# A change to a kernel

A Trainium2 kernel in raw Bass. Each change is traced through the code before it is run; then its result is given, and at the end why.

## The kernel

This version passes the check below. Parts that the changes do not touch are left out, as marked.

~~~python
from contextlib import ExitStack
import concourse.bass as bass
from concourse import mybir
F32 = mybir.dt.float32
F16 = mybir.dt.float16
BF16 = mybir.dt.bfloat16
ALU = mybir.AluOpType
ACT = mybir.ActivationFunctionType
AX_X = mybir.AxisListType.X
B, NTOK, C = 4, 512, 288
NT = NTOK // 128
NK, KC = 3, 96
# ... lines 13 to 16 left out
H, D = 16, 18
NL = 3
FF = 4 * C
NF = FF // 128
NE = 4
WS = 256.0
EPS = 1e-6
FREE = 1
def free_at_start(eng, *sems):
    for sem in sems:
        eng.sem_inc(sem, FREE)
class Order:
    def __init__(self, eng, sem, start=0):
        self.eng, self.sem, self.n = eng, sem, start
    def __call__(self, ins):
        self.n = self.n + 1
        ins.then_inc(self.sem, 1)
# ... lines 34 to 39 stand in the diff
        def sb(name, shape, dt=F32):
            return ctx.enter_context(nc.sbuf_tensor(name, shape, dt))
        def sem(name):
            return nc.alloc_semaphore(name)
# ... lines 44 to 54 left out
        nrm = sb("norm", [KC, 1])
# ... lines 56 to 70 left out
        U = sb("u_factor", [KC, NK, D0])
# ... lines 72 to 81 left out
        A = sb("skew", [D0, 2, B, D0])
# ... lines 83 to 98 left out
        bank = [ctx.enter_context(nc.psum_tensor(f"bank{i}", [128, 512], F32)) for i in range(8)]
        psq, psr = bank[0], bank[1]
# ... lines 101 to 107 stand in the diff
        s_skp, s_sv, s_up = sem("skew_products"), sem("skew_values_ready"), sem("skew_moved")
        s_upT, s_n1p = sem("upper_transposed"), sem("norm_products")
        s_abs, s_hp, s_h = sem("abs_ready"), sem("horner_product"), sem("horner_ready")
# ... lines 111 to 122 left out
        IJ = [(v, c) for v in range(6) for c in range(NK)]
# ... lines 124 to 150 left out
        def _(pool):
# ... lines 152 to 169 left out
            with pool.Fori(0, D0) as k:
                pool.wait_ge(s_sc, k + 1)
                pool.tensor_tensor(nrm[:], n2[:, 0:1], root[:], ALU.pow).then_inc(s_norm, 1)
                pool.wait_ge(s_vt, k + 1)
# ... lines 174 to 179 stand in the diff
            act.activation(e1[:], cT[:], ACT.Exp, scale=-1.0).then_inc(s_e1, 1)
        @block.tensor
        def _(pe):
            free_at_start(pe, s_xt, s_zp, s_dp)
            pe.wait_ge(s_sT, 1)
            pe.wait_ge(s_w, 16)
# ... lines 186 to 441 left out
HD_ROWS = [6 * D, 5 * D, 5 * D]
QK_OFF = [0, 6 * D, 11 * D]
NPARTS = NK * (2 * NK + 1)
NTRI = 6
PRODUCTS = [(0, 0), (0, 1), (0, 2), (1, 0), (1, 1), (2, 0)]
KS_ROWS = len(PRODUCTS) * D
LEAD = 6
SPLITS = [(0, 0), (1, 0), (0, 1)]
# ... lines 450 to 458 left out
def attention_half(nc, io, T, l):
    X, ident, mods = T["x"], T["ident"], T["mods"]
    with nc.cleanup_on_exit(), ExitStack() as ctx:
        def sb(name, shape, dt=F32):
            return ctx.enter_context(nc.sbuf_tensor(f"a{l}_{name}", shape, dt))
        def ps(name, shape=(128, 512)):
# ... lines 465 to 471 stand in the diff
        st6 = sb("ln_stats", [128, NT, 6])
        mv = sb("ln_mean_var", [128, NT, 2])
        ve = sb("ln_var_eps", [128, NT])
        rstd = sb("ln_rstd", [128, NT])
        xn = sb("normalized", [128, NT, C])
        hT = sb("h_parts", [KC, 2, NK, NTOK], F16)
# ... lines 478 to 481 left out
        V = sb("v_with_ones", [128, NT, H, 32])
        QS = sb("q_stack", [128, 2, H, NTOK], BF16)
        KS = sb("k_stack", [128, 2, H, NTOK], BF16)
# ... lines 485 to 489 left out
        on = sb("o_normalized", [128, 2, C])
# ... lines 491 to 503 stand in the diff
        s_st, s_str = sem("st_written"), sem("st_read")
# ... lines 505 to 510 stand in the diff
        ATT_ST, ATT_MM, ATT_DD = 4 * H, 4 * H, 1 + 4
        PROJ_MM, PROJ_DD = 2 * NT, NT
        TURN_ST, TURN_MM, TURN_DD = QKV_ST + ATT_ST, ATT_MM + PROJ_MM, QKV_DD + ATT_DD + PROJ_DD
# ... lines 514 to 519 stand in the diff
            def stacks(i):
# ... lines 521 to 523 left out
                for s in range(NTRI):
                    n = min(3, H - 3 * s)
                    for side, S in ((1, KS), (0, QS)):
                        for r, pq in enumerate(PRODUCTS):
                            sp.dma_start(S[r * D:(r + 1) * D, one(i % 2), 3 * s:3 * s + n, :].squeeze(1),
                                         PT3[s * D:(s + 1) * D, side, 0:n, pq[side], :]).then_inc(s_stk[s], 16)
            sp.wait_ge(s_set, 3)
            stacks(0)
# ... lines 532 to 564 stand in the diff
            pool.wait_ge(s_md, 16 * 4 * B)
        @block.scalar
        def _(act):
            free_at_start(act, s_oT, s_str)
            def qkv(i, st):
                act.wait_ge(s_small, 48)
# ... lines 571 to 577 left out
                for n in range(6):
                    side, c = 1 - n // NK, n % NK
                    M = HD_ROWS[c]
# ... lines 581 to 588 left out
            def attend(i, st):
                for U in range(16):
                    for hd in range(4):
                        act.wait_ge(s_av, FREE + 16 * i + max(0, U - 1))
                        act.wait_ge(s_st, st.n + 1)
                        act.activation(E[:, U % 2, hd, :], st.bank[:], ACT.Exp, scale=float(D) ** -0.5).then_inc(s_str, 1)
                        st.k += 1
                    if U % 4 == 1 and U > 1:
                        o_group(i, U // 4 - 1)
                o_group(i, 3)
# ... lines 599 to 612 left out
        def _(pe):
# ... lines 614 to 628 left out
            def qk_tile(i, n, st):
                pe.wait_ge(s_h, NK * (i + 1))
                pe.wait_ge(s_str, FREE + st.n - 1)
                side, c = 1 - n // NK, n % NK
                to = side * C + QK_OFF[c]
# ... lines 634 to 641 left out
            def by_token(i, t, mm):
                pe.wait_ge(s_oT, FREE + 4 * (i + 1))
                pe.wait_ge(s_mmr, FREE + mm.n - 1)
                for g in range(4):
                    tr = pe.transpose(mm.bank[:, g * 128:(g + 1) * 128], oT[:, g, t * 128:(t + 1) * 128], ident[:])
                tr.then_inc(s_mm, 1)
                mm.k += 1
            def by_channel(i, t, mm):
                pe.wait_ge(s_O, NT * i + t + 1)
                pe.wait_ge(s_mmr, FREE + mm.n - 1)
                for c in range(NK):
                    tr = pe.transpose(mm.bank[0:KC, c * 128:(c + 1) * 128], on[:, t % 2, c * KC:(c + 1) * KC], ident[:])
                tr.then_inc(s_mm, 1)
                mm.k += 1
            def proj_tile(i, t, dd):
                pe.wait_ge(s_oh, NT * i + t + 1)
                pe.wait_ge(s_ddr, FREE + dd.n - 1)
                dense(dd.bank[:, 0:C], lambda k, a, w: oP[:, t % 2, a, k, :], lambda k, a, w: W[:, w, k, 3 * C:4 * C], s_dd)
                dd.k += 1
# ... lines 661 to 672 left out
            def attend(i, st, mm, dd, last):
# ... lines 674 to 682 left out
                for U in range(17):
# ... lines 684 to 686 left out
                    for hd in range(4):
# ... lines 688 to 698 left out
                        if U > 0:
# ... lines 700 to 702 left out
                            pe.wait_ge(s_str, FREE + st0 + 4 * (U - 1) + hd + 1)
                            m = pe.matmul(av[g1 % 2][32 * hd:32 * hd + 32, :], V[:, j1, 4 * g1 + hd, :],
                                          E[:, (U - 1) % 2, hd, :], start=(j1 == 0), stop=(j1 == 3))
                        if hd == 2 and U < 16 and (hm - 1) % 4 == 3 and (hm - 1 < H or not last):
                            transpose_maxima((hm - 1) // 4, mm.n - (3 if more else 0), dd)
# ... lines 708 to 737 stand in the diff
# ... lines 738 to 754 left out
        def _(dve):
            free_at_start(dve, s_mmr, s_ddr)
# ... lines 757 to 779 stand in the diff
                dve.sem_inc(s_go, 1)
                for t in range(NT):
                    dve.bn_aggr(mv[:, t, :], st6[:, t, :]).then_inc(s_dve, 1)
                link.pass_by(NT)
                dve.wait_ge(s_dve, link.n)
                dve.tensor_scalar_add(ve[:], mv[:, :, 1:2].squeeze(2), EPS).then_inc(s_var, 1)
            def normalize(i):
                dve.wait_ge(s_rstd, i + 1)
                for t in range(NT):
                    dve.tensor_scalar(xn[:, t, :], X[:, one(i * NT + t), :].squeeze(1), mv[:, t, 0:1], rstd[:, t:t + 1],
                                      ALU.subtract, ALU.mult).then_inc(s_xn, 1)
            def modulated(link, i, st, dd):
                for n, c in enumerate((0, 1, 2)):
                    src = v32[0:KC, c // 2, :]
                    if c == 1:
                        src = rest[0:KC, :]
# ... lines 796 to 804 left out
            def qk_split(link, i, n, st):
                side, c = 1 - n // NK, n % NK
                M = HD_ROWS[c]
                src = v32[0:M, n % 2, :]
# ... lines 809 to 826 left out
            def maxima_row(i, g, dd):
                dve.wait_ge(s_dd, dd.n + 1)
# ... lines 829 to 831 left out
# ... lines 832 to 843 stand in the diff
                        if hd == 2 and (hm - 1) % 4 == 3 and (hm - 1 < H or not last):
                            maxima_row(i, (hm - 1) // 4, dd)
            def values_and_gate(i):
                if not first(i):
                    dve.wait_ge(s_av, FREE + 16 * i)
                dve.tensor_copy(V[:, :, :, 0:D], Vn[:]).then_inc(s_V, 1)
                dve.wait_ge(s_V, i + 1)
                dve.tensor_copy(gcol[:], mods[:, l, 2, :, one(i)].squeeze(2)).then_inc(s_g, 1)
            def o_rows(link, i, t, mm):
                o = mm.bank[:].rearrange("p (h e) -> p h e", e=32)
                dve.wait_ge(s_mm, mm.n + 1)
                link(dve.reciprocal(rs[:], o[:, :, D:D + 1].squeeze(2)))
                dve.tensor_tensor(on[:, t % 2, :].rearrange("p (h d) -> p h d", d=D), o[:, :, 0:D],
                                  rs[:].unsqueeze(2).to_broadcast([128, H, D]), ALU.mult).then_inc(s_O, 1)
                dve.wait_ge(s_O, NT * i + t + 1)
                dve.sem_inc(s_mmr, 1)
                mm.k += 1
            def o_split(link, i, t, mm):
                dve.wait_ge(s_mm, mm.n + 1)
                src = mm.bank[0:KC, 0:NK * 128].rearrange("p (c n) -> p c n", c=NK)
                split16(link, oP[:, t % 2, 0, :, :], oP[:, t % 2, 1, :, :], src).then_inc(s_oh, 1)
                dve.wait_ge(s_oh, NT * i + t + 1)
# ... lines 866 to 916 stand in the diff
            with dve.Fori(0, B - 2) as i:
# ... lines 918 to 924 stand in the diff
            mm = Uses(mx_banks, 0, BEFORE_MM + (B - 2) * TURN_MM)
            dd = Uses(dd_banks, 0, BEFORE_DD + (B - 2) * TURN_DD)
            attend(link, B - 2, mm, dd, False)
# ... lines 928 to 931 left out
def one(n):
    return slice(n, n + 1) if isinstance(n, int) else bass.ds(n, 1)
# ... lines 934 to 940 stand in the diff
        def sb(name, shape, dt=F32):
            return ctx.enter_context(nc.sbuf_tensor(f"m{l}_{name}", shape, dt))
        def ps(name):
# ... lines 944 to 952 stand in the diff
        mv = sb("ln_mean_var", [128, NT, 2])
        ve = sb("ln_var_eps", [128, NT])
        rstd = sb("ln_rstd", [128, NT])
        xn = sb("normalized", [128, NT, C])
        h32 = sb("h32", [KC, NTOK])
        hT = sb("h_parts", [KC, 2, NK, B * NTOK], F16)
        gcol = sb("gate_of_batch", [KC, NK])
        gbc = sb("gate_rows", [128, B, C])
        g32 = sb("hidden32", [128, 2, NTOK])
        Hs = sb("hidden_parts", [128, 2, 3, NTOK], F16)
        y = sb("branch", [128, C])
        wg = sb("router_w", [KC, NK, NE])
        wgs = sb("router_w_parts", [KC, 2, NK, NE], F16)
# ... lines 966 to 970 left out
        arg = sb("sigmoid_arg", [128, NT, NE])
        cw = sb("expert_weight", [128, B * NT, NE])
        hb = [ps(f"hidden{i}") for i in range(3)]
# ... lines 974 to 1037 stand in the diff
            act.wait_ge(s_small, 32 * len(passes) + (16 if routed else 0))
            def hidden(n, i):
                k = (n * B + i) * NF
                for f in range(NF):
                    act.wait_ge(s_hb, k + f + 1)
                    act.wait_ge(s_hs, FREE + k + max(0, f - 1))
                    act.activation(g32[:, f % 2, :], hb[f % 3][:], ACT.Gelu_apprx_tanh, bias=b1[:, n, f:f + 1],
                                   scale=1.0 / WS).then_inc(s_gelu, 1)
            def router(i):
                act.wait_ge(s_arg, i + 1)
                act.activation(arg[:], arg[:], ACT.Tanh).then_inc(s_th, 1)
# ... lines 1049 to 1057 stand in the diff
                    hidden(n, i)
# ... lines 1059 to 1091 stand in the diff
                    if isinstance(i, int) and i == 0 and n == 0 or not isinstance(i, int):
                        pe.wait_ge(s_w2, NF * n + f + 1)
                    pe.wait_ge(s_hs, FREE + k + f + 1)
                    if f == 0:
                        pe.wait_ge(s_ob, FREE + (n * B + i) * NT)
                    for t in range(NT):
                        for q, (a, w) in enumerate(SPLITS):
# ... lines 1099 to 1105 stand in the diff
                    for c in range(NK):
                        for a, w in SPLITS:
                            mm = pe.matmul(hb[f % 3][:], W1[n % 2][:, w, c, f * 128:(f + 1) * 128],
                                           hT[:, a, c, tokens(i, 0, NTOK)], start=(q == 0), stop=(q == 3 * NK - 1))
                            q += 1
# ... lines 1111 to 1163 stand in the diff
                            last = dve.tensor_tensor(cmp[:, :, e, lo:hi], lg[:, :, lo:hi],
                                                     lg[:, :, e:e + 1].to_broadcast([128, NT, hi - lo]), op)
                            link(last)
                link(dve.tensor_reduce(rank[:], cmp[:], AX_X, ALU.add))
                link(dve.tensor_scalar(sel[:], rank[:], 2.0, None, ALU.is_lt))
                link(dve.tensor_tensor(rank[:], lg[:], sel[:], ALU.mult))
# ... lines 1170 to 1179 stand in the diff
                    dve.wait_ge(s_out, FREE + k + max(0, f - 2))
# ... lines 1181 to 1186 stand in the diff
                    dve.scalar_tensor_tensor(y[:], ob[t][:, 0:C], 1.0 / WS, b2[:, n, :], ALU.mult, ALU.add).then_inc(s_ob, 1)
                    dve.wait_ge(s_ob, FREE + (n * B + i) * NT + t + 1)
                    g = gbc[:, one(i), :].squeeze(1)
                    if routed:
                        link(dve.scalar_tensor_tensor(y[:], y[:], cw[:, one(i * NT + t), n:n + 1].squeeze(1), g, ALU.mult, ALU.mult))
# ... lines 1192 to 1197 stand in the diff
                dve.wait_ge(s_clr, 1)
# ... lines 1199 to 1210 stand in the diff
            for n in range(1, len(passes)):
                with dve.Fori(0, B) as i:
                    mlp(Order(dve, s_dve, i * MLP + start), n, i)
                start += B * MLP
# ... lines 1215 to 1224 stand in the diff
        def sb(name, shape, dt=F32):
            return ctx.enter_context(nc.sbuf_tensor(name, shape, dt))
        T = {
            "x": sb("x_tokens", [128, B * NT, C]),
            "ident": sb("identity", [128, 128]),
# ... lines 1230 to 1235 stand in the diff
        }
        prepare_and_rotate(nc, io, T)
        for l in range(NL_RUN):
            attention_half(nc, io, T, l)
            mlp_half(nc, io, T, l)
        store(nc, T, out)
def store(nc, T, out):
    with ExitStack() as ctx:
# ... lines 1244 to 1246 left out
        def _(sp):
            for b in range(B):
                sp.dma_start(out[b].rearrange("(t p) c -> p t c", p=128), T["x"][:, b * NT:(b + 1) * NT, :]).then_inc(s_out, 16)
            sp.wait_ge(s_out, 16 * B)
def layouts(inputs):
# ... lines 1252 to 1270 left out
    mlp = [("L1_cond_W_fc1", "L1_cond_b_fc1", "L1_cond_W_fc2", "L1_cond_b_fc2", None)]
# ... lines 1272 to 1278 left out
def kernel(**inputs):
# ... lines 1280 to 1283 left out
    io = {k: nc.dram_tensor(f"in_{k}", v.shape, mybir.dt.from_np(v.dtype), kind="ExternalInput").ap()
# ... lines 1285 to 1289 left out
~~~

## The check

Each version is built for the chip and then run in the instruction-level simulator with its race detector on. The run must end, and the outputs must be finite and agree with the reference within bounds. A version can fail by a data race, a semaphore race, a deadlock, NaN or inf, wrong values, a read of memory that it has not written, or a refusal by the build. The simulator fills memory that was never written with NaN and refuses most reads of bytes that still belong to an earlier tile.

## Change 1, to the kernel above

~~~diff
--- before.py
+++ after.py
@@ -34,6 +34,39 @@
         self.eng.wait_ge(self.sem, self.n)
     def pass_by(self, count):
         self.n = self.n + count
+def split(pool, hi, lo, src, s_hi, n, s_done):
+    pool.tensor_scalar(hi, src, WS, None, ALU.mult).then_inc(s_hi, 1)
+    pool.wait_ge(s_hi, n + 1)
+    pool.scalar_tensor_tensor(lo, src, WS, hi, ALU.mult, ALU.subtract).then_inc(s_done, 1)
+def load_w1(sp, io, to, m, sem):
+    sp.dma_start(to[0:KC, :].rearrange("p (c n) -> p c n", c=NK),
+                 io[f"w1_{m}"].rearrange("(c p) n -> p c n", p=KC)).then_inc(sem, 16)
+def load_w2(sp, io, to, m, sem):
+    sp.dma_start(to[:, 0:NF * C].rearrange("p (f n) -> p f n", f=NF),
+                 io[f"w2_{m}"].rearrange("(f p) n -> p f n", p=128)).then_inc(sem, 16)
+def load_attention_weights(sp, io, T, l):
+    v = T["staging"][0:KC, 0:NK * 4 * C].rearrange("p (c n) -> p c n", c=NK)
+    sp.dma_start(v[:, :, 0:3 * C], io[f"qkv_w{l}"].rearrange("(c p) n -> p c n", p=KC)).then_inc(T["s_raw"], 16)
+    sp.dma_start(v[:, :, 3 * C:4 * C], io[f"proj_w{l}"].rearrange("(c p) n -> p c n", p=KC)).then_inc(T["s_raw"], 16)
+def split_w1(pool, raw, W1, s_hi, n, s_done):
+    view = raw[0:KC, :].rearrange("p (c n) -> p c n", c=NK)
+    split(pool, W1[:, 0, :, :], W1[:, 1, :, :], view, s_hi, n, s_done)
+def split_w2(pool, raw, W2, s_hi, n, s_done):
+    for f in range(NF):
+        split(pool, W2[:, 0, f, :], W2[:, 1, f, :], raw[:, f * C:(f + 1) * C], s_hi, n + f, s_done)
+def split_attention_weights(pool, T, s_hi, n, s_done):
+    W = T["w_att"]
+    view = T["staging"][0:KC, 0:NK * 4 * C].rearrange("p (c n) -> p c n", c=NK)
+    for k in range(NK):
+        for side in range(2):
+            heads = view[:, k, side * C:(side + 1) * C].rearrange("p (h d) -> p h d", d=D)
+            for c in range(NK):
+                to = side * C + QK_OFF[c]
+                part = lambda p: W[:, p, k, to:to + HD_ROWS[c]].rearrange("p (h d) -> p h d", d=D)
+                split(pool, part(0), part(1), heads[:, c::NK, :], s_hi, n, s_done)
+                n += 1
+        split(pool, W[:, 0, k, 2 * C:], W[:, 1, k, 2 * C:], view[:, k, 2 * C:], s_hi, n, s_done)
+        n += 1
 def prepare_and_rotate(nc, io, T):
     X, ident, mods = T["x"], T["ident"], T["mods"]
     with nc.cleanup_on_exit(), ExitStack() as ctx:
@@ -101,7 +134,7 @@
         s_p, s_x, s_c, s_w, s_b = sem("p_in"), sem("x_in"), sem("cond_in"), sem("skew_w_in"), sem("skew_b_in")
         s_ad, s_adb = sem("ada_w_in"), sem("ada_b_in")
         s_clear, s_mask = sem("masks_cleared"), sem("masks_ready")
-        s_dve = sem("dve_order")
+        s_dve, s_whi, s_wlo = sem("dve_order"), sem("weights_high"), sem("weights_split")
         s_col, s_prod, s_sc, s_norm = sem("column_ready"), sem("products_ready"), sem("norm2_ready"), sem("norm_ready")
         s_vt, s_kept, s_half = sem("vector_ready"), sem("vector_kept"), sem("half_c_ready")
         s_e1, s_sT = sem("silu_exp_ready"), sem("silu_ready")
@@ -174,6 +207,8 @@
                 pool.tensor_copy(Vn[:, :, bass.ds(k, 1)], vt[:].unsqueeze(2)).then_inc(s_kept, 1)
                 pool.wait_ge(s_half, k + 1)
                 pool.tensor_copy(crow[:, bass.ds(k, 1)], chalf[:]).then_inc(s_kept, 1)
+            pool.wait_ge(T["s_raw"], T["raw_count"])
+            split_attention_weights(pool, T, s_whi, 0, s_wlo)
         @block.scalar
         def _(act):
             act.wait_ge(s_c, 16)
@@ -465,7 +500,7 @@
             return ctx.enter_context(nc.psum_tensor(f"a{l}_{name}", list(shape), F32))
         def sem(name):
             return nc.alloc_semaphore(f"a{l}_{name}")
-        W = sb("w_parts", [KC, 2, NK, 4 * C], F16)
+        W = T["w_att"]
         qkb = sb("qk_bias", [6 * D, 2, NK])
         bv = sb("v_bias", [128, C])
         bp = sb("proj_bias", [128, C])
@@ -491,13 +526,11 @@
         oP = sb("o_parts", [KC, 2, 2, NK, 128], F16)
         gcol = sb("gate_of_batch", [KC, NK])
         gbc = sb("gate_rows", [128, C])
-        y = sb("branch", [128, C])
-        raw = T["staging"]
         st_banks = [ps(f"st{i}") for i in range(2)]
         mx_banks = [ps(f"mx{i}") for i in range(2)]
         dd_banks = [ps(f"dd{i}") for i in range(2)]
         av = [ps(f"av{i}") for i in range(2)]
-        s_small, s_whi, s_wlo, s_set = sem("biases_in"), sem("weights_high"), sem("weights_split"), sem("constants_set")
+        s_small, s_w, s_set = sem("biases_in"), sem("w1_split"), sem("constants_set")
         s_dve, s_var, s_rstd, s_xn = sem("dve_order"), sem("var_ready"), sem("rstd_ready"), sem("xn_ready")
         s_h, s_part, s_V, s_go = sem("h_ready"), sem("qk_parts_ready"), sem("v_ready"), sem("waits_taken")
         s_stk = [sem(f"stack{i}_loaded") for i in range(NTRI)]
@@ -505,6 +538,7 @@
         s_mm, s_mmr = sem("mx_written"), sem("mx_read")
         s_dd, s_ddr = sem("dd_written"), sem("dd_read")
         s_mt, s_md, s_av, s_oT = sem("max_T_ready"), sem("max_row_loaded"), sem("av_unit_done"), sem("o_T_ready")
+        s_hi = sem("w1_high")
         s_g, s_O, s_oh = sem("gate_picked"), sem("o_tokens_ready"), sem("o_parts_ready")
         block = ctx.enter_context(nc.Block())
         QKV_ST, QKV_DD = 8, 5
@@ -514,6 +548,7 @@
         BEFORE_ST, BEFORE_MM, BEFORE_DD = 2 * QKV_ST, 4 * LEAD, 2 * QKV_DD + 1
         @block.sync
         def _(sp):
+            load_w1(sp, io, T["staging"], T["mlp_of"][l][0], T["s_raw"])
             sp.dma_start(qkb[:], io[f"qk_b{l}"]).then_inc(s_small, 16)
             sp.dma_start(bv[:], io[f"qkv_b{l}"][2 * C:3 * C].partition_broadcast(128)).then_inc(s_small, 16)
             sp.dma_start(bp[:], io[f"proj_b{l}"].partition_broadcast(128)).then_inc(s_small, 16)
@@ -532,33 +567,36 @@
             stacks(1)
             with sp.Fori(0, B - 2) as i:
                 stacks(i + 2)
-            sp.wait_ge(s_wlo, NPARTS)
-            sp.dma_start(raw[0:KC, 0:NK * FF].rearrange("p (c n) -> p c n", c=NK),
-                         io[f"w1_{T['mlp_of'][l][0]}"].rearrange("(c p) n -> p c n", p=KC)).then_inc(T["s_raw"], 16)
-        attention_raw = T["raw_count"]
-        T["raw_count"] += 16
+            sp.wait_ge(s_w, 1)
+            load_w2(sp, io, T["staging"], T["mlp_of"][l][0], T["s_raw"])
+        w1_raw = T["raw_count"] + 16
+        T["raw_count"] += 32
         @block.gpsimd
         def _(pool):
-            pool.memset(KS[:], 1.0).then_inc(s_set, 1)
-            pool.memset(QS[:], 0.0).then_inc(s_set, 1)
-            pool.memset(V[:], 1.0).then_inc(s_set, 1)
-            pool.wait_ge(s_set, 3)
             def rsqrt(i):
                 pool.wait_ge(s_var, i + 1)
                 pool.tensor_tensor(rstd[:], ve[:], T["minus_half"][:], ALU.pow).then_inc(s_rstd, 1)
+            rsqrt(0)
+            for i in range(2):
+                pool.memset(KS[96:KS_ROWS + 1, i, :, :], 1.0).then_inc(s_set, 1)
+                pool.wait_ge(s_set, i + 1)
+            pool.memset(V[:], 1.0).then_inc(s_set, 1)
+            pool.wait_ge(s_set, 3)
             def max_row(i, g):
                 pool.wait_ge(s_mt, 4 * i + g + 1)
                 pool.sem_inc(s_go, 1)
                 pool.dma_start(QS[KS_ROWS:KS_ROWS + 1, one(i % 2), 4 * g:4 * g + 4, :].squeeze(1),
                                MT[:, g % 2, :]).then_inc(s_md, 16)
-            rsqrt(0)
+            rsqrt(1)
             max_row(0, 0)
-            rsqrt(1)
+            pool.wait_ge(T["s_raw"], w1_raw)
+            split_w1(pool, T["staging"], T["w1_parts"], s_hi, 0, s_w)
             with pool.Fori(0, B - 2) as i:
-                for g in (1, 2, 3):
+                for g in (1, 2):
                     max_row(i, g)
+                rsqrt(i + 2)
+                max_row(i, 3)
                 max_row(i + 1, 0)
-                rsqrt(i + 2)
             for i in (B - 2, B - 1):
                 for g in range(0 if i == B - 1 else 1, 4):
                     max_row(i, g)
@@ -708,30 +746,25 @@
                     if U > 0:
                         m.then_inc(s_av, 1)
             def between(done, new, st, mm, dd):
-                if done is not None:
-                    by_token(done, 0, mm)
-                    by_token(done, 1, mm)
                 if new is not None:
                     h_chunk(new, 0, st, s_st, s_str)
                     h_chunk(new, 1, dd, s_dd, s_ddr)
                     h_chunk(new, 2, st, s_st, s_str)
                 if done is not None:
-                    by_channel(done, 0, mm)
-                    by_token(done, 2, mm)
-                    by_channel(done, 1, mm)
-                    by_token(done, 3, mm)
+                    by_token(done, 0, mm)
+                    by_token(done, 1, mm)
                 for n in range(6):
                     if new is not None:
                         qk_tile(new, n, st)
-                    if done is not None and n < 2:
-                        proj_tile(done, n, dd)
-                        by_channel(done, n + 2, mm)
+                    if done is not None and 1 <= n < 1 + NT:
+                        proj_tile(done, n - 1, dd)
+                    if done is not None and n < NT:
+                        by_channel(done, n, mm)
+                        if n < 2:
+                            by_token(done, n + 2, mm)
                     if new is not None and n < NT:
                         v_tile(n, dd)
-                    if done is not None and 2 <= n < NT:
-                        proj_tile(done, n, dd)
             st, mm, dd = Uses(st_banks), Uses(mx_banks), Uses(dd_banks)
-            pe.wait_ge(s_wlo, NPARTS)
             between(None, 0, st, mm, dd)
             for h in range(LEAD):
                 for t in range(4):
@@ -757,23 +790,6 @@
             def split16(link, hi, lo, src):
                 link(dve.tensor_copy(hi, src))
                 return dve.tensor_tensor(lo, src, hi, ALU.subtract)
-            def split_weights():
-                dve.wait_ge(T["s_raw"], attention_raw)
-                view = raw[0:KC, 0:NK * 4 * C].rearrange("p (c n) -> p c n", c=NK)
-                parts = []
-                for k in range(NK):
-                    for side in range(2):
-                        heads = view[:, k, side * C:(side + 1) * C].rearrange("p (h d) -> p h d", d=D)
-                        for c in range(NK):
-                            to = side * C + QK_OFF[c]
-                            parts.append((heads[:, c::NK, :], lambda p, k=k, to=to, c=c:
-                                          W[:, p, k, to:to + HD_ROWS[c]].rearrange("p (h d) -> p h d", d=D)))
-                    parts.append((view[:, k, 2 * C:], lambda p, k=k: W[:, p, k, 2 * C:]))
-                for src, dst in parts:
-                    dve.tensor_scalar(dst(0), src, WS, None, ALU.mult).then_inc(s_whi, 1)
-                for n, (src, dst) in enumerate(parts):
-                    dve.wait_ge(s_whi, n + 1)
-                    dve.scalar_tensor_tensor(dst(1), src, WS, dst(0), ALU.mult, ALU.subtract).then_inc(s_wlo, 1)
             def norm(link, i):
                 for t in range(NT):
                     link(dve.bn_stats(st6[:, t, :], X[:, one(i * NT + t), :].squeeze(1)))
@@ -832,12 +848,16 @@
                 dve.wait_ge(s_mt, 4 * i + g + 1)
                 dve.sem_inc(s_ddr, 1)
                 dd.k += 1
-            def attend(link, i, mm, dd, last):
+            def attend(link, i, mm, dd, last, new=None):
                 dve.wait_ge(s_dd, dd.n + 1)
                 dve.tensor_copy(gbc[:], dd.bank[:, 0:C]).then_inc(s_ddr, 1)
                 dd.k += 1
                 for U in range(16):
                     hm = U + LEAD
+                    if new is not None and U == 9:
+                        norm(link, new)
+                    if new is not None and U == 10:
+                        normalize(new)
                     for hd in range(4):
                         if hm < H or not last:
                             take_max(i + hm // H, hm % H, hd, mm)
@@ -866,51 +886,48 @@
                 dve.sem_inc(s_mmr, 1)
                 mm.k += 1
             def update(link, i, t, dd):
+                y = xn[:, t, :]
                 dve.wait_ge(s_dd, dd.n + 1)
-                dve.scalar_tensor_tensor(y[:], dd.bank[:, 0:C], 1.0 / WS, bp[:], ALU.mult, ALU.add).then_inc(s_ddr, 1)
+                dve.scalar_tensor_tensor(y, dd.bank[:, 0:C], 1.0 / WS, bp[:], ALU.mult, ALU.add).then_inc(s_ddr, 1)
                 dve.wait_ge(s_ddr, FREE + dd.n + 1)
                 dd.k += 1
-                link(dve.tensor_tensor(y[:], y[:], gbc[:], ALU.mult))
+                link(dve.tensor_tensor(y, y, gbc[:], ALU.mult))
                 xt = X[:, one(i * NT + t), :].squeeze(1)
-                link(dve.tensor_tensor(xt, xt, y[:], ALU.add))
+                link(dve.tensor_tensor(xt, xt, y, ALU.add))
             def between(link, done, new, st, mm, dd):
                 if new is not None:
-                    norm(link, new)
+                    modulated(link, new, st, dd)
                 if done is not None:
                     o_rows(link, done, 0, mm)
                     o_rows(link, done, 1, mm)
-                if new is not None:
-                    normalize(new)
-                    modulated(link, new, st, dd)
-                if done is not None:
-                    o_split(link, done, 0, mm)
-                    o_rows(link, done, 2, mm)
-                    o_split(link, done, 1, mm)
-                    o_rows(link, done, 3, mm)
                 if new is not None and not first(new):
                     for s in range(NTRI):
                         dve.wait_ge(s_stk[s], 16 * 12 * new)
                 for n in range(6):
                     if new is not None:
                         qk_split(link, new, n, st)
-                    if done is not None and n < 2:
-                        update(link, done, n, dd)
-                        o_split(link, done, n + 2, mm)
+                    if done is not None and 1 <= n < 1 + NT:
+                        update(link, done, n - 1, dd)
+                    if done is not None and n < NT:
+                        o_split(link, done, n, mm)
+                        if n < 2:
+                            o_rows(link, done, n + 2, mm)
                     if new is not None and n < NT:
                         v_rows(n, dd)
-                    if done is not None and 2 <= n < NT:
-                        update(link, done, n, dd)
-            split_weights()
             dve.wait_ge(s_small, 48)
-            dve.wait_ge(s_set, 3)
             link = Order(dve, s_dve)
             st, mm, dd = Uses(st_banks), Uses(mx_banks), Uses(dd_banks)
+            norm(link, 0)
+            normalize(0)
             between(link, None, 0, st, mm, dd)
+            norm(link, 1)
+            normalize(1)
             for h in range(LEAD):
                 for t in range(4):
                     take_max(0, h, t, mm)
                 if h == 4:
                     maxima_row(0, 0, dd)
+            dve.wait_ge(s_set, 3)
             values_and_gate(0)
             between(link, None, 1, st, mm, dd)
             before, turn = link.n, 8 + 3 + 18 + NT * (1 + 1 + 2)
@@ -918,7 +935,7 @@
                 link = Order(dve, s_dve, i * turn + before)
                 st, mm = Uses(st_banks, TURN_ST * i, BEFORE_ST + ATT_ST), Uses(mx_banks, TURN_MM * i, BEFORE_MM)
                 dd = Uses(dd_banks, TURN_DD * i, BEFORE_DD)
-                attend(link, i, mm, dd, False)
+                attend(link, i, mm, dd, False, i + 2)
                 values_and_gate(i + 1)
                 between(link, i, i + 2, st, mm, dd)
             link = Order(dve, s_dve, before + (B - 2) * turn)
@@ -934,7 +951,7 @@
 def first(i):
     return isinstance(i, int) and i == 0
 def mlp_half(nc, io, T, l):
-    X, ident, mods, raw = T["x"], T["ident"], T["mods"], T["staging"]
+    X, ident, mods = T["x"], T["ident"], T["mods"]
     passes = T["mlp_of"][l]
     routed = len(passes) > 1
     with nc.cleanup_on_exit(), ExitStack() as ctx:
@@ -944,9 +961,10 @@
             return ctx.enter_context(nc.psum_tensor(f"m{l}_{name}", [128, 512], F32))
         def sem(name):
             return nc.alloc_semaphore(f"m{l}_{name}")
-        W1 = [sb("w1_even", [KC, 2, NK, FF], F16)] + ([sb("w1_odd", [KC, 2, NK, FF], F16)] if routed else [])
+        W1 = [T["w1_parts"]] + ([sb("w1_odd", [KC, 2, NK, FF], F16)] if routed else [])
         W2 = [sb("w2_even", [128, 2, NF, C], F16)] + ([sb("w2_odd", [128, 2, NF, C], F16)] if routed else [])
-        raw2 = sb("w2_raw", [128, NF, C])
+        raw1 = T["staging"]
+        raw2 = sb("w2_raw", [128, NF * C]) if routed else None
         b1 = sb("b1", [128, len(passes), NF])
         b2 = sb("b2_rows", [128, len(passes), C])
         st6 = sb("ln_stats", [128, NT, 6])
@@ -974,64 +992,65 @@
         ob = [ps(f"out{t}") for t in range(NT)]
         DD = ps("dd")
         s_small, s_raw2, s_w1, s_w2 = sem("biases_in"), sem("w2_raw_in"), sem("w1_split"), sem("w2_split")
-        s_dve, s_pool, s_var, s_rstd, s_xn, s_h = (sem("dve_order"), sem("pool_order"), sem("var_ready"), sem("rstd_ready"),
+        s_dve, s_var, s_rstd, s_xn, s_h = (sem("dve_order"), sem("var_ready"), sem("rstd_ready"),
                                                    sem("xn_ready"), sem("h_ready"))
         s_dd, s_ddev, s_g, s_th, s_arg, s_cw = (sem("dd_written"), sem("dd_read"), sem("gate_picked"), sem("tanh_ready"),
                                                 sem("arg_ready"), sem("weights_ready"))
         s_hb, s_gelu, s_hs, s_out, s_ob = (sem("hidden_written"), sem("gelu_done"), sem("hidden_split"), sem("out_added"),
                                                 sem("out_read"))
+        s_hi, s_wlo = sem("weights_high"), sem("attention_weights_split")
         s_wgs, s_clr, s_go = sem("router_w_split"), sem("cleared"), sem("waits_taken")
         block = ctx.enter_context(nc.Block())
         DDL = NK + 1 + (1 if routed else 0)
+        PE_STEPS, DVE_STEPS = (2, 4, 6, 7, 8), (0, 1, 3, 5, 7, 8)
         base_raw = T["raw_count"]
         @block.sync
         def _(sp):
-            sp.dma_start(raw2[:], io[f"w2_{passes[0]}"].rearrange("(f p) n -> p f n", p=128)).then_inc(s_raw2, 16)
             for n, m in enumerate(passes):
                 sp.dma_start(b1[:, n, :], io[f"b1_{m}"]).then_inc(s_small, 16)
                 sp.dma_start(b2[:, n, :], io[f"b2_{m}"].partition_broadcast(128)).then_inc(s_small, 16)
             if routed:
                 sp.dma_start(wg[:], io["gate_w"].rearrange("(c p) n -> p c n", p=KC)).then_inc(s_small, 16)
             for n, m in enumerate(passes[1:], 1):
-                sp.wait_ge(s_w1, n)
-                sp.dma_start(raw[0:KC, :].rearrange("p (c n) -> p c n", c=NK),
-                             io[f"w1_{m}"].rearrange("(c p) n -> p c n", p=KC)).then_inc(T["s_raw"], 16)
-                sp.wait_ge(s_w2, NF * n)
-                sp.dma_start(raw2[:], io[f"w2_{m}"].rearrange("(f p) n -> p f n", p=128)).then_inc(s_raw2, 16)
+                if n == 1:
+                    sp.wait_ge(s_w2, NF)
+                else:
+                    sp.wait_ge(s_w1, n - 1)
+                load_w1(sp, io, raw1, m, T["s_raw"])
+                if n > 1:
+                    sp.wait_ge(s_w2, NF * n)
+                load_w2(sp, io, raw2, m, s_raw2)
             if l + 1 < NL:
-                sp.wait_ge(s_w1, len(passes))
+                if routed:
+                    sp.wait_ge(s_w1, len(passes) - 1)
+                else:
+                    sp.wait_ge(s_w2, NF)
                 load_attention_weights(sp, io, T, l + 1)
         T["raw_count"] = base_raw + 16 * (len(passes) - 1) + (32 if l + 1 < NL else 0)
         @block.gpsimd
         def _(pool):
-            order = Order(pool, s_pool)
             if routed:
                 pool.memset(cmp[:], 0.0).then_inc(s_clr, 1)
             def rsqrt(i):
                 pool.wait_ge(s_var, i + 1)
                 pool.tensor_tensor(rstd[:], ve[:], T["minus_half"][:], ALU.pow).then_inc(s_rstd, 1)
-            def split(dst, src, done):
-                order(pool.tensor_scalar(src, src, WS, 1.0, ALU.mult, ALU.mult))
-                order(pool.tensor_copy(dst(0), src))
-                pool.tensor_tensor(dst(1), src, dst(0), ALU.subtract).then_inc(*done)
-            def split_w1(n):
-                pool.wait_ge(T["s_raw"], base_raw + 16 * n)
+            rsqrt(0)
+            pool.wait_ge(T["s_raw"], base_raw)
+            split_w2(pool, raw1, W2[0], s_hi, 0, s_w2)
+            for i in range(1, B):
+                rsqrt(i)
+            done = NF
+            for n in range(1, len(passes)):
                 if n >= 2:
                     pool.wait_ge(s_out, FREE + NF * B * (n - 1))
-                v = raw[0:KC, :].rearrange("p (c n) -> p c n", c=NK)
-                split(lambda p: W1[n % 2][:, p, :, :], v, (s_w1, 1))
-            def split_w2(n):
-                pool.wait_ge(s_raw2, 16 * (n + 1))
-                for f in range(NF):
-                    split(lambda p: W2[n % 2][:, p, f, :], raw2[:, f, :], (s_w2, 1))
-            rsqrt(0)
-            split_w1(0)
-            split_w2(0)
-            for i in range(1, B):
-                rsqrt(i)
-            for n in range(1, len(passes)):
-                split_w1(n)
-                split_w2(n)
+                pool.wait_ge(T["s_raw"], base_raw + 16 * n)
+                split_w1(pool, raw1, W1[n % 2], s_hi, done, s_w1)
+                pool.wait_ge(s_raw2, 16 * n)
+                split_w2(pool, raw2, W2[n % 2], s_hi, done + 1, s_w2)
+                done += 1 + NF
+            if l + 1 < NL:
+                pool.wait_ge(T["s_raw"], T["raw_count"])
+                split_attention_weights(pool, T, s_hi, done, s_wlo)
         @block.scalar
         def _(act):
             free_at_start(act, s_gelu)
@@ -1049,9 +1068,9 @@
             if routed:
                 router(0)
             with act.Fori(0, B - 1) as i:
+                hidden(0, i)
                 if routed:
                     router(i + 1)
-                hidden(0, i)
             hidden(0, B - 1)
             for n in range(1, len(passes)):
                 with act.Fori(0, B) as i:
@@ -1059,33 +1078,40 @@
         @block.tensor
         def _(pe):
             free_at_start(pe, s_out)
-            def layernorm(i):
+            def chunk(i, c):
                 dd = DDL * i
                 pe.wait_ge(s_xn, NT * (i + 1))
-                for c in range(NK):
-                    pe.wait_ge(s_ddev, dd + c)
-                    for t in range(NT):
-                        mm = pe.transpose(DD[0:KC, t * 128:(t + 1) * 128], xn[:, t, c * KC:(c + 1) * KC], ident[:])
-                    mm.then_inc(s_dd, 1)
+                pe.wait_ge(s_ddev, FREE + dd + c)
+                for t in range(NT):
+                    mm = pe.transpose(DD[0:KC, t * 128:(t + 1) * 128], xn[:, t, c * KC:(c + 1) * KC], ident[:])
+                mm.then_inc(s_dd, 1)
+            def gate(i):
                 pe.wait_ge(s_g, i + 1)
-                pe.wait_ge(s_ddev, dd + NK)
+                pe.wait_ge(s_ddev, FREE + DDL * i + NK)
                 for c in range(NK):
                     mm = pe.matmul(DD[:, c * KC:(c + 1) * KC], gcol[:, c:c + 1].to_broadcast([KC, 128]),
                                    ident[0:KC, 0:KC], start=True, stop=True)
                 mm.then_inc(s_dd, 1)
-                if routed:
-                    pe.wait_ge(s_wgs, 1)
-                    pe.wait_ge(s_ddev, dd + NK + 1)
-                    pe.wait_ge(s_h, NK * (i + 1))
-                    for t in range(NT):
-                        n = 0
-                        for c in range(NK):
-                            for a, w in SPLITS:
-                                mm = pe.matmul(DD[:, t * NE:(t + 1) * NE], hT[:, a, c, tokens(i, t, 128)], wgs[:, w, c, :],
-                                               start=(n == 0), stop=(n == 3 * NK - 1))
-                                n += 1
-                    mm.then_inc(s_dd, 1)
-            def mlp(n, i):
+            def router(i):
+                pe.wait_ge(s_wgs, 1)
+                pe.wait_ge(s_ddev, FREE + DDL * i + NK + 1)
+                pe.wait_ge(s_h, NK * (i + 1))
+                for t in range(NT):
+                    n = 0
+                    for c in range(NK):
+                        for a, w in SPLITS:
+                            mm = pe.matmul(DD[:, t * NE:(t + 1) * NE], hT[:, a, c, tokens(i, t, 128)], wgs[:, w, c, :],
+                                           start=(n == 0), stop=(n == 3 * NK - 1))
+                            n += 1
+                mm.then_inc(s_dd, 1)
+            def layernorm(i, step):
+                if step < NK:
+                    chunk(i, step)
+                elif step == NK:
+                    gate(i)
+                elif routed and step == NK + 1:
+                    router(i)
+            def mlp(n, i, ahead=None):
                 k = (n * B + i) * NF
                 pe.wait_ge(s_h, NK * (i + 1) if n == 0 else NK * B)
                 def out(f):
@@ -1099,7 +1125,8 @@
                             mm = pe.matmul(ob[t][:, 0:C], Hs[:, a, f % 3, t * 128:(t + 1) * 128], W2[n % 2][:, w, f, :],
                                            start=(f == 0 and q == 0), stop=(f == NF - 1 and q == 2))
                     mm.then_inc(s_out, 1)
-                pe.wait_ge(s_w1, n + 1)
+                if n:
+                    pe.wait_ge(s_w1, n)
                 for f in range(NF):
                     pe.wait_ge(s_gelu, FREE + k + max(0, f - 2))
                     q = 0
@@ -1111,53 +1138,58 @@
                     mm.then_inc(s_hb, 1)
                     if f >= 2:
                         out(f - 2)
+                    if ahead is not None and f in PE_STEPS:
+                        layernorm(ahead, PE_STEPS.index(f))
                 out(NF - 2)
                 out(NF - 1)
-            layernorm(0)
+            for step in range(NK + 2):
+                layernorm(0, step)
             with pe.Fori(0, B - 1) as i:
-                layernorm(i + 1)
-                mlp(0, i)
+                mlp(0, i, i + 1)
             mlp(0, B - 1)
             for n in range(1, len(passes)):
                 with pe.Fori(0, B) as i:
                     mlp(n, i)
         @block.vector
         def _(dve):
-            free_at_start(dve, s_hs, s_ob)
-            def layernorm(link, i):
+            free_at_start(dve, s_hs, s_ob, s_ddev)
+            def layernorm(link, i, step):
                 dd = DDL * i
-                for t in range(NT):
-                    link(dve.bn_stats(st6[:, t, :], X[:, one(i * NT + t), :].squeeze(1)))
-                dve.sem_inc(s_go, 1)
-                for t in range(NT):
-                    dve.bn_aggr(mv[:, t, :], st6[:, t, :]).then_inc(s_dve, 1)
-                link.pass_by(NT)
-                dve.wait_ge(s_dve, link.n)
-                dve.tensor_scalar_add(ve[:], mv[:, :, 1:2].squeeze(2), EPS).then_inc(s_var, 1)
-                dve.tensor_copy(gcol[:], mods[:, l, 5, :, one(i)].squeeze(2)).then_inc(s_g, 1)
-                dve.wait_ge(s_rstd, i + 1)
-                dve.wait_ge(s_dd, dd)
-                for t in range(NT):
-                    dve.tensor_scalar(xn[:, t, :], X[:, one(i * NT + t), :].squeeze(1), mv[:, t, 0:1], rstd[:, t:t + 1],
-                                      ALU.subtract, ALU.mult).then_inc(s_xn, 1)
-                for c in range(NK):
+                if step == 0:
+                    for t in range(NT):
+                        link(dve.bn_stats(st6[:, t, :], X[:, one(i * NT + t), :].squeeze(1)))
+                    dve.sem_inc(s_go, 1)
+                    for t in range(NT):
+                        dve.bn_aggr(mv[:, t, :], st6[:, t, :]).then_inc(s_dve, 1)
+                    link.pass_by(NT)
+                    dve.wait_ge(s_dve, link.n)
+                    dve.tensor_scalar_add(ve[:], mv[:, :, 1:2].squeeze(2), EPS).then_inc(s_var, 1)
+                    dve.tensor_copy(gcol[:], mods[:, l, 5, :, one(i)].squeeze(2)).then_inc(s_g, 1)
+                elif step == 1:
+                    dve.wait_ge(s_rstd, i + 1)
+                    for t in range(NT):
+                        dve.tensor_scalar(xn[:, t, :], X[:, one(i * NT + t), :].squeeze(1), mv[:, t, 0:1], rstd[:, t:t + 1],
+                                          ALU.subtract, ALU.mult).then_inc(s_xn, 1)
+                elif 2 <= step < 2 + NK:
+                    c = step - 2
                     dve.wait_ge(s_dd, dd + c + 1)
                     dve.tensor_scalar(h32[:], DD[0:KC, :], mods[:, l, 4, c, one(i)], mods[:, l, 3, c, one(i)],
                                       ALU.mult, ALU.add).then_inc(s_ddev, 1)
-                    dve.wait_ge(s_ddev, dd + c + 1)
+                    dve.wait_ge(s_ddev, FREE + dd + c + 1)
                     v = lambda p: hT[:, p, c, tokens(i, 0, NTOK)]
                     link(dve.tensor_copy(v(0), h32[:]))
                     dve.tensor_tensor(v(1), h32[:], v(0), ALU.subtract).then_inc(s_h, 1)
                     dve.wait_ge(s_h, NK * i + c + 1)
-                dve.wait_ge(s_dd, dd + NK + 1)
-                dve.tensor_copy(gbc[:, one(i), :].squeeze(1), DD[:, 0:C]).then_inc(s_ddev, 1)
-                if routed:
+                elif step == 2 + NK:
+                    dve.wait_ge(s_dd, dd + NK + 1)
+                    dve.tensor_copy(gbc[:, one(i), :].squeeze(1), DD[:, 0:C]).then_inc(s_ddev, 1)
+                elif routed and step == 3 + NK:
                     router(link, i, dd)
             def router(link, i, dd):
                 dve.wait_ge(s_dd, dd + NK + 2)
                 dve.tensor_scalar(lg[:], DD[:, 0:NT * NE].rearrange("p (t e) -> p t e", e=NE), 1.0 / WS, None,
                                   ALU.mult).then_inc(s_ddev, 1)
-                dve.wait_ge(s_ddev, dd + NK + 2)
+                dve.wait_ge(s_ddev, FREE + dd + NK + 2)
                 for e in range(NE):
                     for lo, hi, op in ((0, e, ALU.is_ge), (e + 1, NE, ALU.is_gt)):
                         if lo < hi:
@@ -1170,10 +1202,11 @@
                 link(dve.tensor_reduce(tot[:], rank[:], AX_X, ALU.add))
                 dve.scalar_tensor_tensor(arg[:], tot[:].unsqueeze(2).to_broadcast([128, NT, NE]), -0.5, lg[:], ALU.mult,
                                          ALU.add).then_inc(s_arg, 1)
+            def expert_weights(link, i):
                 dve.wait_ge(s_th, i + 1)
                 link(dve.tensor_scalar(arg[:], arg[:], 0.5, 0.5, ALU.mult, ALU.add))
                 dve.tensor_tensor(cw[:, tokens(i, 0, NT, NT), :], arg[:], sel[:], ALU.mult).then_inc(s_cw, 1)
-            def mlp(link, n, i):
+            def mlp(link, n, i, ahead=None):
                 k = (n * B + i) * NF
                 for f in range(NF):
                     dve.wait_ge(s_gelu, FREE + k + f + 1)
@@ -1181,6 +1214,11 @@
                     v = lambda p: Hs[:, p, f % 3, :]
                     link(dve.tensor_copy(v(0), g32[:, f % 2, :]))
                     dve.tensor_tensor(v(1), g32[:, f % 2, :], v(0), ALU.subtract).then_inc(s_hs, 1)
+                    if ahead is not None:
+                        if f in DVE_STEPS:
+                            layernorm(link, ahead, DVE_STEPS.index(f))
+                if ahead is not None and routed:
+                    layernorm(link, ahead, 3 + NK)
                 dve.wait_ge(s_out, FREE + k + NF)
                 for t in range(NT):
                     xt = X[:, one(i * NT + t), :].squeeze(1)
@@ -1192,6 +1230,8 @@
                     else:
                         link(dve.tensor_tensor(y[:], y[:], g, ALU.mult))
                     link(dve.tensor_tensor(xt, xt, y[:], ALU.add))
+                if ahead is not None and routed:
+                    expert_weights(link, ahead)
             dve.wait_ge(s_small, 32 * len(passes) + (16 if routed else 0))
             link = Order(dve, s_dve)
             if routed:
@@ -1199,12 +1239,14 @@
                 link(dve.tensor_scalar(wg[:], wg[:], WS, None, ALU.mult))
                 link(dve.tensor_copy(wgs[:, 0, :, :], wg[:]))
                 dve.tensor_tensor(wgs[:, 1, :, :], wg[:], wgs[:, 0, :, :], ALU.subtract).then_inc(s_wgs, 1)
-            layernorm(link, 0)
+            for step in range(4 + NK):
+                layernorm(link, 0, step)
+            if routed:
+                expert_weights(link, 0)
             start, LN, MLP = link.n, 2 * NT + NK + (6 + 4 + 1 if routed else 0), NF + 2 * NT
             with dve.Fori(0, B - 1) as i:
                 link = Order(dve, s_dve, i * (LN + MLP) + start)
-                layernorm(link, i + 1)
-                mlp(link, 0, i)
+                mlp(link, 0, i, i + 1)
             link = Order(dve, s_dve, start + (B - 1) * (LN + MLP))
             mlp(link, 0, B - 1)
             start = link.n
@@ -1215,10 +1257,6 @@
 def tokens(i, t, n, per=NTOK):
     at0 = i * per + t * 128
     return slice(at0, at0 + n) if isinstance(i, int) else bass.ds(at0, n)
-def load_attention_weights(sp, io, T, l):
-    v = T["staging"][0:KC, 0:NK * 4 * C].rearrange("p (c n) -> p c n", c=NK)
-    sp.dma_start(v[:, :, 0:3 * C], io[f"qkv_w{l}"].rearrange("(c p) n -> p c n", p=KC)).then_inc(T["s_raw"], 16)
-    sp.dma_start(v[:, :, 3 * C:4 * C], io[f"proj_w{l}"].rearrange("(c p) n -> p c n", p=KC)).then_inc(T["s_raw"], 16)
 NL_RUN = NL
 def build(nc, io, out):
     with ExitStack() as ctx:
@@ -1230,6 +1268,8 @@
             "minus_half": sb("minus_half", [128, NT]),
             "mods": sb("mods", [KC, NL, 6, NK, B]),
             "staging": sb("raw_weights", [128, NK * FF]),
+            "w_att": sb("w_att_parts", [KC, 2, NK, 4 * C], F16),
+            "w1_parts": sb("w1_parts", [KC, 2, NK, FF], F16),
             "s_raw": nc.alloc_semaphore("raw_weights_in"),
             "raw_count": 32,
             "mlp_of": [[0], [1, 2, 3, 4], [5]],
~~~

### Trace

1. Diff in order.
 - New helpers `split`, `load_w1`, `load_w2`, `split_w1`, `split_w2`, `split_attention_weights` work on `staging` and `w_att` or W1/W2 parts.
 - Prepare: Pool waits `T["s_raw"]` and splits into `w_att`; sems `s_whi`, `s_wlo`.
 - Attention: `W` becomes `w_att`; `y`, `raw` and the DVE split go; `s_w`, `s_hi` are new; w1 loads first, w2 after `s_w`; the QS memset goes and the KS memset narrows; `rsqrt` moves.
 - Attention `between` is reordered on PE and DVE; `norm`/`normalize` move into `attend` at U=9 and 10; `update` uses `xn[:, t, :]`.
 - MLP: W1[0] is `w1_parts`; pass 0's w2 comes from `staging`; the layernorm of i+1 is woven into `mlp(0, i)`; `s_ddev` gains FREE; the ACT router follows `hidden`.
 - Build: `w_att` and `w1_parts` become persistent.

2. Does `s_raw` still count right? It starts at 32, and prepare's Pool waits 32. Attention 0: `w1_raw` = 48, then raw_count = 64. w2 is issued after `sp.wait_ge(s_w, 1)`, which follows Pool's wait at 48, so two loads never mix at that wait. MLP 0: `base_raw` = 64, raw_count = 96, and Pool waits 96 for both attention DMAs in full. Layer 1: 112 for w1, 128 for w2, then passes n=1..3 at 144, 160, 176; each next load waits `s_w1` n-1, after Pool consumed the last. Attention weights reach 208. Layer 2: 224, 240. All agree.

3. Is `staging` overwritten while read? w2 over w1 waits `s_w`; w1 of pass 1 over w2 waits `s_w2 >= NF`; attention weights wait `s_w1 >= len-1` or `s_w2 >= NF`. Widths: w1 3·1152 = 3456, w2 9·288 = 2592; both fit 3456. `raw2` at n=1 is fresh, and later loads wait `NF * n`.

4. The next attention block loads w1 into `staging` at once, while PE reads `w_att`; nothing waits on the last `s_wlo`. The Block end stands between them and gives an order. The Block's exit code is not printed. The all-engine barrier, where described, is a drain plus wait on each engine, and the Trainium skill's PSUM page says a drain waits for the engine to go fully idle. On that reading Pool's last write has landed; this stays a residual risk.

5. `split` on Pool: hi increments `s_hi`, the wait is n+1, then lo reads hi. Attention n runs 0..20, equal to NPARTS = 21. MLP: w2 uses 0..8, done=9 for w1, 10..18 for w2, done=19. Every wait is exact. Operands are SBUF only, so the GPSIMD PSUM ban is not touched. Is `scalar_tensor_tensor` allowed on Pool? The old Pool code used three other ops; the Trainium skill does not say it is refused or supported. Open, small.

6. W1 reuse: n=2 writes `w1_parts` after `s_out >= FREE + NF*B*(1)`, so pass 0 has finished. PE waits `s_w1 >= n` for n≥1; for n=0 the split happened in attention. PE's last read of `w1_parts` lies a block earlier than the next write.

7. Memsets. KS rows 96..108 are set (KS_ROWS = 108, start 96, 13 partitions), rows 0..107 come from `stacks` after `s_set >= 3`, row 108 keeps 1.0. QS rows 0..107 come from the stacks, row 108 from `max_row`. Could a max matmul read QS row 108 early? From batch 2 the slot would hold an older batch's maxima there, so that pass likely stops at row 107; the matmul lines are left out. V: `dve.wait_ge(s_set, 3)` now stands before `values_and_gate(0)`, the first shown V write.

8. Pool against DVE in attention. Start: rsqrt(0), memsets, rsqrt(1), max_row(0,0). DVE: norm(0), between, norm(1), then maxima. In a turn, maxima fall at U=2 (g=1), 6 (g=2), 10 hd 2 (g=3), 14 (next g=0). norm is at U=9 and normalize at the start of U=10; Pool's `rsqrt(i + 2)` sits between g=2 and g=3. There is no circular wait. `split_w1` waits only on a DMA issued first.

9. `xn` shared with `y`: `modulated(new)` consumes all three chunks from PE before update(0) at n=1 writes xn[:,0]. normalize(new) at U=10 of the next turn follows the linked adds. rstd: normalize's reads finished before PE's transposes (`s_xn`), which DVE waited for before the next `s_var`.

10. `between` order. mm on PE: tok0, tok1, ch0, tok2, ch1, tok3, ch2, ch3; on DVE: rows0, rows1, split0, rows2, split1, rows3, split2, split3. dd on both: h1, v0, p0, v1, p1, v2, p2, v3, p3. `on[0]` is rewritten by rows2 after split0 waited for ch0. oP[0] is rewritten by split2 at n=2, after update(0) at n=1 waited for proj0. Bank counts match TURN_MM and TURN_DD. Links per turn remain 8+3+18+16.

11. MLP weave with f=0..8. PE chunks after f=2,4,6, gate 7, router 8; DVE: norm 0, normalize 1, chunks 3,5,7, gbc 8, router after. PE's gate at f=7 needs DVE's chunk 2 at f=7, which needs gelu 7; hb 7 is issued earlier in the same f, and gelu 7 needs hs of f=5. PE's router at f=8 needs gbc at DVE f=8, which needs gelu 8 (hb 8 already issued, hs of f=6) and out(5) from PE f=7. That closes. DVE then waits `s_out` k+9, from out(7), out(8), whose hs are done. ACT: hidden(0,i), then router(i+1); `expert_weights` comes last. No cycle.

12. `s_ddev`: DVE adds FREE at start; PE waits FREE+dd+c, DVE FREE+dd+c+1. DD is written only after the previous read. The dropped `dve.wait_ge(s_dd, dd)` is covered: DVE waited every chunk and the gate of i before step 1 of i+1. Links: 8+3+(6+4+1) and 9+8 match LN and MLP. hT, gbc and cw for i+1 use other columns.

13. Space in attention, partly inferred. Persistent: 18432+512+16+864+3·13824 = 61296. Shown local: biases and statistics 2488, xn 4608, hT 6144, V 8192, QS+KS 65536, on 2304, oP 3072, gcol+gbc 1164 = 93508. Left-out tiles, guessed from use: stack parts 18432, v32 and rest 6144, E 16384, oT 8192, MT 512, MX and rs 192, Vn 4608 = 54464. The sum is 209268, against about 212,800. Dtypes are unseen, so the total cannot be settled; prepare's buffers are unseen too. MLP routed is far lower.

14. No fault follows from the printed lines. The riskiest new access is PE's read of `w_att` with no wait on `s_wlo`, closed by the Block boundary after Pool's split. Next come unseen space, then the Pool opcode. The forecast is a pass, with a build refusal as the main alternative.

Verdict before the run: it passes the check (chance of passing: 72 in 100).

### Result

The version was refused by the build.

~~~text
ValueError: I-191: Engine Pool is invalid for TensorScalarPtr instruction. Must be DVE. A scalar_tensor_tensor runs only on the Vector engine (DVE), and the compiler refuses the program. Use nc.vector.scalar_tensor_tensor
  line 183, in prepare_and_rotate: @block.gpsimd
  line 211, in _: split_attention_weights(pool, T, s_whi, 0, s_wlo)
  line 66, in split_attention_weights: split(pool, part(0), part(1), heads[:, c::NK, :], s_hi, n, s_done)
  line 40, in split: pool.scalar_tensor_tensor(lo, src, WS, hi, ALU.mult, ALU.subtract).then_inc(s_done, 1)
~~~

## Trying a fix

The message says that a `scalar_tensor_tensor` runs only on DVE. Its line 40 is the third instruction line of the new helper `split`, which every Pool split calls; line 211 is only the first call, for `w_att`. Step 5 left this opcode open. The same instruction was legal in the old `split_weights`, because `dve` issued it. A repair on Pool can form `src * WS - hi` from operations Pool already ran: scale `src` in place, copy it to `hi`, subtract. That makes two ordered writes before `lo`, so call `n` must wait for `2 * n + 1` and `2 * n + 2` on `s_hi`. Mending `split` covers `split_w1`, `split_w2` and `split_attention_weights`, and keeps the work off DVE. The other printed uses are on `dve`.

~~~diff
--- before.py
+++ after.py
@@ -36,7 +36,9 @@
         self.n = self.n + count
 def split(pool, hi, lo, src, s_hi, n, s_done):
-    pool.tensor_scalar(hi, src, WS, None, ALU.mult).then_inc(s_hi, 1)
-    pool.wait_ge(s_hi, n + 1)
-    pool.scalar_tensor_tensor(lo, src, WS, hi, ALU.mult, ALU.subtract).then_inc(s_done, 1)
+    pool.tensor_scalar(src, src, WS, None, ALU.mult).then_inc(s_hi, 1)
+    pool.wait_ge(s_hi, 2 * n + 1)
+    pool.tensor_copy(hi, src).then_inc(s_hi, 1)
+    pool.wait_ge(s_hi, 2 * n + 2)
+    pool.tensor_tensor(lo, src, hi, ALU.subtract).then_inc(s_done, 1)
 def load_w1(sp, io, to, m, sem):
     sp.dma_start(to[0:KC, :].rearrange("p (c n) -> p c n", c=NK),
~~~

All three operations are ones the old MLP split issued on Pool. Each source slice is scaled once, and staging reloads inside a block still wait for `s_done` increments. The calls number 0 to 20 in the first block and run on through `done` in the MLP, so the doubled counts stay exact. No tile is added. The build stopped before attention, so its tight SBUF total or a fault in the reordered code may now show; a pass is more likely. Chance of passing: 69 in 100.

The patched version failed with a data race.

~~~text
RaceCondition: Serialization hazard (Pool instruction with Q7 core 6 writing SBUF partitions 96-111 then Pool instruction with Q7 core 0 writing SBUF partitions 96-111): the earlier instruction is Pool instruction #343 and engine Pool is only synchronized with Pool instructions through #342 when the current instruction issues; two Q7 cores both reading, or both writing, the same 16 SBUF partitions at the same time can corrupt data and hang the Pool engine (seen on trn2 hardware). Make the Pool engine wait for the earlier instruction's completion before it issues the current one.
Earlier instruction:
I-1875 :  PL TensorTensor wait:S[a0_var_ready]>=1 out=[dt.float32@a0_ln_rstd_set:[[4, 128], [1, 4]]] in=[dt.float32@a0_ln_var_eps_set:[[4, 128], [1, 4]], dt.float32@minus_half_set:[[4, 128], [1, 4]]] op=AluOpType.pow  update:S[a0_rstd_ready]++1
Current instruction:
[cut]
~~~

### A second try, on top of the first

The Pool opcode refusal is gone, and the build got through; a second fault of the change now shows. The earlier instruction is `rsqrt(0)`, Pool #343, over partitions 0 to 127, in which Q7 core 6 writes 96-111. The text of the current one is cut, but core 0 writing 96-111 fits the narrowed `pool.memset(KS[96:KS_ROWS + 1, i, :, :], 1.0)`: cores count from its start partition 96. The change moved `rsqrt(0)` in front of it, and no wait lies between, so Pool is known complete only through #342. Pool has to wait for `s_rstd` to reach 1 before the first memset; that keeps the early `rsqrt(0)`. The second KS memset and the one of `V` already wait on `s_set`, and the other printed Pool compute operands start at partition 0.

~~~diff
--- before.py
+++ after.py
@@ -580,4 +580,5 @@
                 pool.tensor_tensor(rstd[:], ve[:], T["minus_half"][:], ALU.pow).then_inc(s_rstd, 1)
             rsqrt(0)
+            pool.wait_ge(s_rstd, 1)
             for i in range(2):
                 pool.memset(KS[96:KS_ROWS + 1, i, :, :], 1.0).then_inc(s_set, 1)
~~~

The wait counts the increment of `rsqrt(0)` itself, so core 6 has finished before core 0 touches 96-111. Only Pool increments `s_rstd`, and `rsqrt(1)` comes after the wait, so no uncounted increment races it. `s_var` comes from DVE's `norm(link, 0)`, which needs nothing of these memsets, so no cycle forms. The attention tiles evidently fit. What remains is a fault in the reordered attention or MLP steps that the simulator had not reached. Chance of passing: 73 in 100.

The patched version passed the check.

The run confirms both patches together: the check passes, though the patched version was not run on a chip. They cure the faults: Pool issues no refused instruction, and the first `KS` memset starts after `rsqrt(0)` has completed. The order added is what each needs. Given up are the two-instruction form of `split` and any overlap of `rsqrt(0)` with that memset. No further printed place needs mending.

## Why change 1 failed

Two rules decide the case. The first comes from the build's message: this opcode belongs to DVE. Before the change the lines kept to it, since `split_weights` ran on `dve` and Pool's MLP split used `tensor_scalar`, `tensor_copy` and `tensor_tensor`.

The second is that consecutive Pool instructions are no barrier between Q7 cores, which the Trainium skill states on its GPSIMD Engine Reference page. The cores are counted from the operand's start partition, so a `[128, NT]` operand and one that starts at 96 give the same partitions to different cores. Before the change the printed memsets of attention covered whole tiles from partition 0, and `rsqrt(0)` came after them and after a wait, so each core kept its own partitions.

On a chip. The build refuses this version, so no program exists and nothing reaches a chip.

The trace in hindsight. The forecast was wrong. Step 5 reached the right place: it asked "Is `scalar_tensor_tensor` allowed on Pool?", noted that the old Pool code used three other ops, and closed with "Open, small." Its size was assumed, not argued. The diff held the evidence: the removed Pool `split` spent three instructions, the first an in-place scaling, on what `split_weights` on DVE did in two, and each printed `scalar_tensor_tensor` before the change was issued by `dve`. Step 14 then ranked it below a Block boundary and an unseen space total, though that opcode is already met in `prepare_and_rotate`, before any tile of attention is allocated.

The second fault was missed altogether. Step 7 wrote down "start 96, 13 partitions" and step 8 the order "rsqrt(0), memsets", but neither put the two together and asked which Q7 core serves which partitions. So step 14's "No fault follows from the printed lines" was false: the order, the two start partitions and the missing wait are all printed.

Step 3's "Widths: w1 3·1152 = 3456, w2 9·288 = 2592" is right. Step 13's guess of left-out tiles settled nothing, as it said. The patched version keeps the `w_att` read with no wait on `s_wlo` and the same tiles, so neither fails this check.

To carry over. When a change moves work from DVE to Pool, check each opcode against what Pool already issues in the passing code; if Pool there used a longer sequence for the same arithmetic, treat the shorter DVE form, here `scalar_tensor_tensor`, as a likely build refusal. When it narrows or reorders Pool instructions, compare the start partition of each with those of the earlier Pool instructions that no wait has covered, and look for a wait wherever they differ and the partitions overlap.
